# A change to a kernel

A Trainium2 kernel in raw Bass. Each change is traced through the code before it is run; then its result is given, and at the end why.

## The inputs

From the reference program:

~~~python
kernel_name = 'mk_lm_tower_d1_tok_ids1024_r4_e734ad'
~~~

The reference program's inputs, by name, type and shape:

~~~text
x: int32 [64, 256]
L0_tok_embeddings: float32 [50257, 256]
L0_attn_Wq: float32 [256, 256]
L0_attn_bq: float32 [256]
L0_attn_Wk: float32 [256, 256]
L0_attn_bk: float32 [256]
L0_attn_Wv: float32 [256, 256]
L0_attn_bv: float32 [256]
L0_attn_Wo: float32 [256, 256]
L0_attn_bo: float32 [256]
L0_attn_head_mask: float32 [16]
L0_ffn_Ws1: float32 [256, 128]
L0_ffn_Ws2: float32 [128, 256]
L0_ffn_W1: float32 [8, 256, 128]
L0_ffn_W2: float32 [8, 128, 256]
L0_ffn_Wr: float32 [256, 8]
~~~

## The kernel

This version passes the check below. Parts that the changes do not touch are left out, as marked.

~~~python
import concourse.bass as bass
from concourse import mybir
from contextlib import ExitStack
F32 = mybir.dt.float32
F32R = mybir.dt.float32r
BF16 = mybir.dt.bfloat16
I32 = mybir.dt.int32
ALU = mybir.AluOpType
ACT = mybir.ActivationFunctionType
AX = mybir.AxisListType
P = 128
TERMS = [(0, 0), (0, 1), (0, 2), (1, 0), (1, 1), (2, 0)]
PIECES = (3, 2, 1)
EPS = 1e-5
def wait(eng, sem, value):
    if not isinstance(value, int) or value > 0:
        eng.wait_ge(sem, value)
def waits_apart(eng, held, *waits):
    if all(isinstance(value, int) for _, value in waits):
        for sem, value in waits:
            wait(eng, sem, value)
    else:
        waits = [(sem, eng.to_reg(value)) for sem, value in waits]
        eng.wait_ge(*held)
        for sem, value in waits:
            eng.wait_ge(sem, value)
def tower(nc, ids, emb, wq, bq, wk, bk, wv, bv, wo, bo, mask, ws1, ws2, w1, w2, wr, out):
    SEQS, TOK, D = out.shape
    HEADS = 16
    HD = D // HEADS
    CH = TOK // P
    DC = D // P
    HC = P // HD
    GH = 4
    F = ws1.shape[1]
    EXPERTS = wr.shape[1]
    ROWS = len(TERMS) * HD
    SROWS = ROWS + 2
    W = DC * TOK
    ctx = ExitStack()
    with ctx:
        def sb(name, shape, dt=F32):
            return ctx.enter_context(nc.sbuf_tensor(name, shape, dt))
        def bank(name):
            return ctx.enter_context(nc.psum_tensor(name, [P, W], F32))
        def sem(name):
            return ctx.enter_context(nc.semaphore(name))
        parts_dram = nc.dram_tensor("parts_dram", [2, 3, D, TOK], BF16, kind="Internal").ap()
        max_dram = nc.dram_tensor("max_dram", [2, 2, HEADS // 2 * TOK], BF16, kind="Internal").ap()
        sums_dram = nc.dram_tensor("sums_dram", [2, GH, DC * TOK], F32, kind="Internal").ap()
        inv_dram = nc.dram_tensor("inv_dram", [2 * GH, DC * TOK], F32, kind="Internal").ap()
        o_dram = nc.dram_tensor("o_dram", [2, GH, HD, DC * TOK], F32, kind="Internal").ap()
        z_dram = nc.dram_tensor("z_dram", [SEQS, TOK, D], F32, kind="Internal").ap()
# ... lines 54 to 57 left out
        def halves(name, shape):
            return sb(name + "_hi", shape, F32R), sb(name + "_lo", shape, F32R)
# ... lines 60 to 71 left out
        mv = sb("mv", [P, 2 * CH, 2])
        rs = sb("rs", [P, 5, 2 * CH])
        xn = sb("xn", [P, CH, D])
        xT_2 = halves("xT", [P, DC, TOK])
        qk = sb("qk", [P, 2, DC, TOK])
        qk_rest = sb("qk_rest", [P, 2, DC, TOK])
        parts = sb("parts", [P, 2, 3, DC, TOK], BF16)
        stack_q = [sb(f"stack_q{i}", [P, HEADS, TOK], BF16) for i in range(3)]
        stack_k = [sb(f"stack_k{i}", [P, HEADS, TOK], BF16) for i in range(3)]
        stacks = (stack_q, stack_k)
        v = sb("v", [P, 3, CH, HEADS, 2 * HD])
        neg_max = [sb(f"neg_max{u}", [P, P]) for u in range(2)]
# ... lines 84 to 92 left out
        xb = sb("xb", [P, 3, CH, D])
        h1 = sb("h1", [P, CH, D])
        stat2 = sb("stat2", [P, CH, 6])
        z = sb("z", [P, CH, D])
# ... lines 97 to 104 left out
        o_sb = sb("o_sb", [P, CH, D])
        logits = sb("logits", [P, SEQS * CH, EXPERTS])
        gap = sb("gap", [P, SEQS * CH])
        first_w = sb("first_w", [P, 4, SEQS * CH])
        best = sb("best", [P, SEQS * CH])
        prob = sb("prob", [P, SEQS * CH, EXPERTS])
        any_p = sb("any_p", [P, P])
        flag_f = sb("flag_f", [1, 1])
# ... lines 113 to 122 left out
        consts_made = sem("consts_made")
        ones_made, v_ones_made = sem("ones_made"), sem("v_ones_made")
        zeros_made = sem("zeros_made")
        wo_masked = sem("wo_masked")
# ... lines 127 to 130 left out
        xb_done = sem("xb_done")
        ln1_stats = sem("ln1_stats")
        ln_chain = sem("ln_chain")
        xn_done = sem("xn_done")
        xT_ready = sem("xT_ready")
        xT_hi, xT_lo = sem("xT_hi_done"), sem("xT_lo_done")
        q_ready, k_ready, v_ready = sem("q_ready"), sem("k_ready"), sem("v_ready")
        qk_done = sem("qk_done")
        part0_done = sem("part0_done")
        rest_done = [sem("q_rest_done"), sem("k_rest_done")]
        part1_done = sem("part1_done")
        part2_done = sem("part2_done")
        parts_out = [sem("q_parts_out"), sem("k_parts_out")]
        stacked = [sem("q_stacked"), sem("k_stacked")]
# ... lines 145 to 159 left out
        h1_ready, h1_done = sem("h1_ready"), sem("h1_done")
        ln2_stats = sem("ln2_stats")
        z_done = sem("z_done")
        z_out = sem("z_out")
        zT_ready, zT_hi, zT_lo = sem("zT_ready"), sem("zT_hi_done"), sem("zT_lo_done")
        hid_ready, relu_done, hid_done = sem("hid_ready"), sem("relu_done"), sem("hid_done")
        hid_hi, hid_lo = sem("hid_hi_done"), sem("hid_lo_done")
# ... lines 167 to 177 left out
        STEPS = SEQS + 4
        FIRST = 5
        LAST = FIRST + (SEQS - 2 - FIRST) // 3 * 3
        def stages(t):
            return tuple(0 <= t - lag < SEQS for lag in range(5))
        def steps(eng, step):
            for t in range(FIRST):
                step(t, t % 3, stages(t), True)
            with eng.Fori(FIRST, LAST - 2, 3) as t:
                for i in range(3):
                    step(t + i if i else t, (FIRST + i) % 3, (True,) * 5, False)
            for t in range(LAST, STEPS):
                step(t, t % 3, stages(t), True)
        held = (consts_made, CONSTS)
        def each_sequence(eng, body):
            body(0)
            with eng.Fori(1, SEQS) as s:
                body(s)
        def rest(eng, t, which):
            wait(eng, qk_done, 2 * DC * t + DC * (which + 1))
            wait(eng, part0_done, 2 * DC * t + DC * (which + 1))
            wait(eng, part1_done, 2 * t + which - 1)
            wait(eng, part2_done, 2 * t + which - 1)
            eng.tensor_tensor(qk_rest[:, which, :, :], qk[:, which, :, :], parts[:, which, 0, :, :],
                               ALU.subtract).then_inc(rest_done[which], 1)
        def load_max(eng, s, half, turn):
            wait(eng, max_out[half], 16 * (s + 1))
            eng.dma_start(stack_q[turn][ROWS:SROWS, 8 * half:8 * half + 8, :],
                         max_dram[half].rearrange("j (h n) -> j h n", n=TOK)).then_inc(max_in[half], 16)
        block = ctx.enter_context(nc.Block())
        @block.sync
        def _(sp):
            chunks = "(c p) n -> p c n"
            sp.dma_start(ids_sb[:, :], ids).then_inc(ids_in, 16)
            sp.dma_start(wq_sb[:, :, :], wq.rearrange(chunks, p=P)).then_inc(qkv_in, 16)
            sp.dma_start(wk_sb[:, :, :], wk.rearrange(chunks, p=P)).then_inc(qkv_in, 16)
            sp.dma_start(bqk[:, 0:DC], bq).then_inc(qkv_in, 16)
            sp.dma_start(bqk[:, DC:2 * DC], bk).then_inc(qkv_in, 16)
            sp.dma_start(wv_sb[:, :, :], wv.rearrange(chunks, p=P)).then_inc(qkv_in, 16)
            sp.dma_start(bv_sb[:, :], bv.partition_broadcast(P)).then_inc(qkv_in, 16)
# ... lines 218 to 223 left out
            for j in range(3):
                sp.dma_start(wr_sb[:, j, :, 32 * j:32 * j + EXPERTS], wr.rearrange(chunks, p=P)).then_inc(weights_in, 16)
            def step(t, turn, on, edge):
                a, b, c, d, e = on
                if d:
                    s = t - 3
                    waits_apart(sp, held, (oT_done, 2 * s + 2), (sums_in, 16 * s), (o_in, 16 * s))
                    sp.dma_start(sums_dram.rearrange("g i n -> i g n"),
                                 oT[HD::P // GH, :, :, :].rearrange("i g c n -> i g (c n)")).then_inc(sums_out, 16)
# ... lines 233 to 236 left out
                if d:
                    waits_apart(sp, held, (sums_out, 16 * s + 16), (inv_done, s))
                    sp.dma_start(sums[:, :], sums_dram.rearrange("g i (k n) -> (g i k) n", n=HEADS * TOK // P)).then_inc(sums_in, 16)
                if e:
                    wait(sp, z_done, CH * (t - 3))
                    sp.dma_start(z_dram[bass.ds(t - 4, 1), :, :].rearrange("o (c p) n -> p (o c) n", p=P), z[:, :, :]).then_inc(z_out, 16)
                if d:
                    waits_apart(sp, held, (o_out, GH * 16 * s + GH * 16), (o_turned_done, s))
                    sp.dma_start(o_packed[:, :, :].rearrange("p c n -> p (c n)"), o_dram.rearrange("g i r n -> (g i r) n")).then_inc(o_in, 16)
                    waits_apart(sp, held, (inv_done, s + 1), (inv_in, 16 * s))
                    sp.dma_start(inv_dram.rearrange("k (m n) -> (k m) n", n=HEADS * TOK // P), inv_sums[:, :]).then_inc(inv_out, 16)
                def save_parts(which):
                    waits_apart(sp, held, (stacked[which], 16 * len(PIECES) * t), (part2_done, 2 * t + which + 1))
                    sp.dma_start(parts_dram[which].rearrange("k (c p) n -> p k c n", p=P),
                                 parts[:, which, :, :, :]).then_inc(parts_out[which], 16)
                def load_stack(which):
                    waits_apart(sp, held, (parts_out[which], 16 * t + 16), (t_ready, HEADS * (t - 2)))
                    src = parts_dram[which].rearrange("k (d h) n -> d k (h n)", d=HD)
                    dst = stacks[which][turn][:, :, :].rearrange("r h n -> r (h n)")
                    row = 0
                    for part, terms in enumerate(PIECES):
                        rows = src[:, part:part + 1, :].broadcast_to([HD, terms, HEADS * TOK]) if which == 0 else src[:, 0:terms, :]
                        sp.dma_start(dst[row:row + terms * HD, :], rows).then_inc(stacked[which], 16)
                        row += terms * HD
                if a:
# ... lines 262 to 277 left out
            steps(sp, step)
            sp.wait_ge(out_out, 16 * SEQS)
            sp.wait_ge(z_out, 16 * SEQS)
        @block.gpsimd
        def _(pool):
            def constants():
                pool.memset(ident[:, :], 0.0).then_inc(consts_made, 1)
                pool.wait_ge(consts_made, 1)
                pool.affine_select(out=ident[:, :], in_=ident[:, :], compare_op=ALU.not_equal, fill=1.0, base=0,
                                   pattern=[[-1, P]], channel_multiplier=1).then_inc(consts_made, 1)
                pool.memset(minus_half[:, :], -0.5).then_inc(consts_made, 1)
                pool.wait_ge(consts_made, CONSTS)
            def zeros():
                pool.memset(any_p[:, :], 0.0).then_inc(zeros_made, 1)
                pool.memset(wr_sb[:, :, :, :], 0.0).then_inc(zeros_made, 1)
                for u in range(2):
                    pool.memset(neg_max[u][:, :], 0.0).then_inc(zeros_made, 1)
                pool.memset(lgT[:, :], 0.0).then_inc(zeros_made, 1)
            def gather(s, turn):
                wait(pool, x_in, 16 * CH * s)
                pool.tensor_copy(ids_now[:, :], ids_sb[:, bass.ds(CH * s, CH)]).then_inc(ids_picked, 1)
                waits_apart(pool, held, (ids_picked, s + 1), (xb_done, s - 2), (xn_done, CH * (s - 2)))
                for c in range(CH):
                    pool.indirect_dma_start(out=x[:, turn, c, :], out_offset=None, in_=emb,
                                            in_offset=bass.IndirectOffsetOnAxis(ap=ids_now[:, c:c + 1], axis=0)
                                            ).then_inc(x_in, 16)
            def rsqrt(t, of_x, of_h1):
                n = 6 * (t + 1)
                waits = [(ln1_stats, 2 * CH * (t + 2))] if of_x else []
                waits += [(ln2_stats, 2 * CH * (t - 3))] if of_h1 else []
                waits_apart(pool, held, *waits)
                now = slice(0 if of_x else CH, 2 * CH if of_h1 else CH)
                ve, y, yy, f, r = (rs[:, i, now] for i in range(5))
                pool.tensor_scalar(ve, mv[:, now, 1], EPS, None, ALU.add).then_inc(ln_chain, 1)
                wait(pool, ln_chain, n + 1)
                pool.tensor_tensor(y, ve, minus_half[:, now], ALU.pow).then_inc(ln_chain, 1)
                wait(pool, ln_chain, n + 2)
                pool.tensor_tensor(yy, y, y, ALU.mult).then_inc(ln_chain, 1)
                wait(pool, ln_chain, n + 3)
                pool.tensor_tensor(f, yy, ve, ALU.mult).then_inc(ln_chain, 1)
                waits_apart(pool, held, (ln_chain, n + 4))
                pool.tensor_scalar(yy, f, -0.5, 1.5, ALU.mult, ALU.add).then_inc(ln_chain, 1)
                wait(pool, ln_chain, n + 5)
                pool.tensor_tensor(r, y, yy, ALU.mult).then_inc(ln_chain, 1)
            def third_part(t, which):
                wait(pool, part1_done, 2 * t + which + 1)
                wait(pool, parts_out[which], 16 * t)
                wait(pool, rest_done[which], t + 1)
                pool.tensor_tensor(parts[:, which, 2, :, :], qk_rest[:, which, :, :], parts[:, which, 1, :, :],
                                   ALU.subtract).then_inc(part2_done, 1)
            def step(t, turn, on, edge):
                a, b, c, d, e = on
                if b:
                    s = t - 1
                    if edge and t == 1:
                        pool.wait_ge(weights_in, 16 * WEIGHTS)
                    wait(pool, h1_done, s - 2)
                    wait(pool, x_in, 16 * CH * (s + 1))
                    for ch in range(CH):
                        ins = pool.tensor_tensor(xb[:, (turn - 1) % 3, ch, :], x[:, (turn - 1) % 3, ch, :], bo_sb[:, :], ALU.add)
                    ins.then_inc(xb_done, 1)
                rsqrt(t, not edge or t + 1 < SEQS, e)
                if not edge or t + 2 < SEQS:
                    gather(t + 2, (turn + 2) % 3)
                if a:
                    third_part(t, 0)
                    rest(pool, t, 1)
                    third_part(t, 1)
                if e:
                    wait(pool, relu_done, t - 3)
                    wait(pool, hid_lo, t - 4)
                    pool.tensor_tensor(hid[:, :], hid_relu[:, :], hid_relu[:, :], ALU.mult).then_inc(hid_done, 1)
                if d:
                    s = t - 3
                    wait(pool, inv_in, 16 * (s + 1))
                    wait(pool, o_in, 16 * (s + 1))
                    wait(pool, o_hi, s)
                    pool.tensor_tensor(o_turned[:, :, :], o_packed[:, :, :], inv_wide[:, :, :], ALU.mult).then_inc(o_turned_done, 1)
                if e:
                    wait(pool, hid_hi, t - 3)
                    wait(pool, hid_done, t - 3)
                    wait(pool, y_ready, t - 4)
                    pool.tensor_tensor(hid_2[1][:, :], hid[:, :], hid_2[0][:, :].bitcast(F32), ALU.subtract).then_inc(hid_lo, 1)
                if d:
                    wait(pool, o_hi, t - 2)
                    wait(pool, o_turned_done, t - 2)
                    wait(pool, h1_ready, t - 3)
                    pool.tensor_tensor(o_2[1][:, :, :], o_turned[:, :, :], o_2[0][:, :, :].bitcast(F32), ALU.subtract).then_inc(o_lo, 1)
            constants()
            pool.wait_ge(ids_in, 16)
            gather(0, 0)
            gather(1, 1)
            zeros()
            rsqrt(-1, True, False)
            steps(pool, step)
        @block.scalar
        def _(act):
            act.wait_ge(qkv_in, 16 * QKV)
            act.wait_ge(consts_made, CONSTS)
            for w, w_2 in ((wq_sb, wq_2), (wk_sb, wk_2), (wv_sb, wv_2)):
                act.activation(w_2[0][:, :, :], w[:, :, :], ACT.Copy).then_inc(qkv_hi, 1)
            def first_max_part(s, half):
                wait(act, max_turned, 2 * s + half + 1)
                wait(act, max_out[half], 16 * s)
                act.activation(max_parts[half][:, 0, :], g_bank[1][0:HEADS, 0:P], ACT.Copy).then_inc(max_hi, 1)
            def save_max(s, half):
                wait(act, max_lo, 2 * s + half + 1)
                act.dma_start(max_dram[half].rearrange("j (r q) -> r j q", q=P), max_parts[half][:, :, :]).then_inc(max_out[half], 16)
            def take_output(s, pair):
                wait(act, pv_ready, 4 * s + 2 * pair + 2)
                wait(act, sums_out, 16 * s)
                wait(act, o_out, GH * 16 * s)
                act.activation(oT[:, :, pair, :], o_bank[pair][:, :].rearrange("p (g n) -> p g n", g=2),
                               ACT.Copy).then_inc(oT_done, 1)
            def take_qk(s, which, bank):
                wait(act, (q_ready, k_ready)[which], s + 1)
                wait(act, rest_done[which], s)
                wait(act, part2_done, 2 * s + which - 1)
                wait(act, parts_out[which], 16 * s)
                for ch in range(DC):
                    for dst, done in ((qk[:, which, ch, :], qk_done), (parts[:, which, 0, ch, :], part0_done)):
                        act.activation(dst, bank[:, ch * TOK:(ch + 1) * TOK], ACT.Identity,
                                       bias=bqk[:, which * DC + ch:which * DC + ch + 1]).then_inc(done, 1)
            def step(t, turn, on, edge):
                a, b, c, d, e = on
                if edge and t == 1:
                    act.wait_ge(wo_masked, DC)
                    act.activation(wo_2[0][:, :, :], wo_sb[:, :, :], ACT.Copy).then_inc(w_hi, 1)
# ... lines 406 to 408 left out
                for h in range(HEADS):
                    if h == 0 and a:
                        wait(act, xT_ready, t + 1)
                        wait(act, v_ready, t)
                        act.activation(xT_2[0][:, :, :], g_bank[0][:, :].rearrange("p (c n) -> p c n", c=DC), ACT.Copy).then_inc(xT_hi, 1)
# ... lines 414 to 436 left out
                    if h == 6 and e:
                        wait(act, zT_ready, t - 3)
                        wait(act, lg_ready, t - 4)
                        act.activation(zT_2[0][:, :, :], g_bank[0][:, :].rearrange("p (c n) -> p c n", c=DC), ACT.Copy).then_inc(zT_hi, 1)
# ... lines 441 to 448 left out
                    if h == 11 and e:
                        wait(act, lg_ready, t - 3)
                        at = 32 * ((turn + 1) % 3)
                        if edge and t == 4:
                            act.wait_ge(zeros_made, ZEROS)
                        if turn == 2:
                            wait(act, lg_turned, t - 2)
                        act.activation(lgT[at:at + 32, :], g_bank[0][at:at + 32, 0:TOK], ACT.Copy).then_inc(lg_done, 1)
                    if h == 3 and c:
                        save_max(t - 2, 1)
# ... lines 459 to 462 left out
            steps(act, step)
            act.wait_ge(gap_done, SEQS + 2)
            act.activation(first_w[:, 0, :], gap[:, :], ACT.Exp).then_inc(route_exp, 1)
            act.wait_ge(flag_done, 1)
            flag = act.value_load(flag_i[0:1, 0:1], min_val=0, max_val=1)
            with act.If(flag > 0):
                def route_one(s):
                    act.wait_ge(e_zT_ready, s + 1)
                    act.activation(zT[:, :, :], g_bank[0][:, :].rearrange("p (c n) -> p c n", c=DC), ACT.Copy).then_inc(e_zT_done, 1)
                    for e in range(EXPERTS):
                        act.wait_ge(e_hid_ready, s * EXPERTS + (e + 1))
                        act.activation(hid_relu[:, :], g_bank[1][:, 0:TOK], ACT.Relu).then_inc(e_relu_done, 1)
                        act.wait_ge(e_relu_done, s * EXPERTS + (e + 1))
                        act.activation(hid[:, :], hid_relu[:, :], ACT.Square).then_inc(e_hid_done, 1)
                each_sequence(act, route_one)
        @block.vector
        def _(dve):
            for i in range(3):
                dve.memset(v[:, i, :, :, HD:2 * HD], 1.0).then_inc(v_ones_made, 1)
            dve.wait_ge(consts_made, CONSTS)
            def statistics(src, s, stat, at, stats, chain):
                wait(dve, ln_chain, chain)
                for ch in range(CH):
                    dve.bn_stats(stat[:, ch, :], src[:, ch, :]).then_inc(stats, 1)
                for ch in range(CH):
                    waits_apart(dve, held, (stats, 2 * CH * s + ch + 1))
                    dve.bn_aggr(mv[:, at + ch, :], stat[:, ch, :]).then_inc(stats, 1)
            def norm(dst, src, s, at, stats, chain, done):
                wait(dve, ln_chain, chain)
                wait(dve, stats, 2 * CH * (s + 1))
                for ch in range(CH):
                    dve.tensor_scalar(dst[:, ch, :], src[:, ch, :], mv[:, at + ch, 0:1], rs[:, 4, at + ch:at + ch + 1],
                                      ALU.subtract, ALU.mult).then_inc(done, 1)
            def norm_x_1(s, turn):
                wait(dve, x_in, 16 * CH * (s + 1))
                statistics(x[:, turn, :, :], s, stat1, 0, ln1_stats, 6 * s)
            def norm_x_2(s, turn):
                wait(dve, xT_ready, s)
                norm(xn, x[:, turn, :, :], s, 0, ln1_stats, 6 * (s + 1), xn_done)
            def second_max_part(s, half):
                wait(dve, max_hi, 2 * s + half + 1)
                dve.tensor_tensor(max_parts[half][:, 1, :], g_bank[1][0:HEADS, 0:P], max_parts[half][:, 0, :],
                                  ALU.subtract).then_inc(max_lo, 1)
            def step(t, turn, on, edge):
                a, b, c, d, e = on
                if edge and t == 2:
                    dve.wait_ge(w_hi, 4)
                    for w, (hi, lo) in ((wo_sb[:, :, :], (x[:, :, :] for x in wo_2)), (ws1_sb[:, :, :], (x[:, :, :] for x in ws1_2)),
                                        (ws2_sb[:, :], (x[:, :] for x in ws2_2)),
                                        (wr_sb[:, :, :, :].rearrange("p j c n -> p (j c n)"),
                                         (x[:, :, :, :].rearrange("p j c n -> p (j c n)") for x in wr_2))):
                        dve.tensor_tensor(lo, w, hi.bitcast(F32), ALU.subtract).then_inc(w_lo, 1)
                if edge and t == 1:
                    dve.wait_ge(zeros_made, ZEROS)
                    dve.wait_ge(weights_in, 16 * WEIGHTS)
                    for ch in range(DC):
                        dve.tensor_scalar(wo_sb[:, ch, :], wo_raw[:, ch, :], mask_sb[:, ch:ch + 1], None, ALU.mult).then_inc(wo_masked, 1)
                for h in range(HEADS):
                    if h == 11 and b:
                        second_max_part(t - 1, 0)
                    if edge and t == 0 and h in (6, 8, 12):
                        dve.memset(stack_k[(6, 8, 12).index(h)][ROWS:SROWS, :, :], 1.0).then_inc(ones_made, 1)
                    if h == 1 and a:
                        wait(dve, xT_hi, t + 1)
                        wait(dve, v_ready, t)
                        dve.tensor_tensor(xT_2[1][:, :, :], g_bank[0][:, :].rearrange("p (c n) -> p c n", c=DC),
                                          xT_2[0][:, :, :].bitcast(F32), ALU.subtract).then_inc(xT_lo, 1)
                    if b:
                        n = HEADS * (t - 1) + h
                        half = h // 8
                        wait(dve, s_ready, n + 1)
                        wait(dve, max_turned, 2 * (t - 1) + half - 1)
                        at = (h % 8) * CH
                        dve.tensor_reduce(neg_max[half][:, at:at + CH], s_bank[h % 2][:, :].rearrange("p (c n) -> p c n", c=CH),
                                          AX.X, ALU.max, negate=True).then_inc(max_done, 1)
                    if h == 0 and e:
                        s = t - 4
                        wait(dve, h1_ready, s + 1)
                        wait(dve, xb_done, s + 1)
                        wait(dve, y_done, s)
                        dve.tensor_tensor(h1[:, :, :], g_bank[1][:, :].rearrange("p (c n) -> p c n", c=CH),
                                          xb[:, (turn - 4) % 3, :, :], ALU.add).then_inc(h1_done, 1)
                    if h == 2 and c:
                        second_max_part(t - 2, 1)
                    if h == 1 and e:
                        wait(dve, h1_done, t - 3)
                        statistics(h1[:, :, :], t - 4, stat2, CH, ln2_stats, 6 * (t + 1))
                    if h == 4 and e:
                        wait(dve, zT_ready, t - 4)
                        wait(dve, z_out, 16 * (t - 4))
                        norm(z, h1[:, :, :], t - 4, CH, ln2_stats, 6 * (t + 2), z_done)
                    if h == 7 and e:
                        wait(dve, zT_hi, t - 3)
                        wait(dve, lg_ready, t - 4)
                        dve.tensor_tensor(zT_2[1][:, :, :], g_bank[0][:, :].rearrange("p (c n) -> p c n", c=DC),
                                          zT_2[0][:, :, :].bitcast(F32), ALU.subtract).then_inc(zT_lo, 1)
                    for which in range(2):
                        if h == (5, 7)[which] and a:
                            if which == 0:
                                rest(dve, t, 0)
                            wait(dve, rest_done[which], t + 1)
                            wait(dve, parts_out[which], 16 * t)
                            dve.tensor_copy(parts[:, which, 1, :, :], qk_rest[:, which, :, :]).then_inc(part1_done, 1)
                    if h == 6 and d:
                        s = t - 3
                        wait(dve, sums_in, 16 * (s + 1))
                        wait(dve, inv_out, 16 * s)
                        dve.reciprocal(inv_sums[:, :], sums[:, :]).then_inc(inv_done, 1)
                    if h == 8 and a:
                        wait(dve, v_ready, t + 1)
                        wait(dve, pv_ready, 4 * (t - 2))
                        for ch in range(CH):
                            ins = dve.tensor_tensor(v[:, turn, ch, :, 0:HD],
                                                    g_bank[1][:, ch * D:(ch + 1) * D].rearrange("p (h e) -> p h e", e=HD),
                                                    bv_sb[:, :].rearrange("p (h e) -> p h e", e=HD), ALU.add)
                        ins.then_inc(v_done, 1)
                    if h == 12 and e and turn == 1:
                        s = t - 4
                        waits_apart(dve, held, (lg_turned, s + 3))
                        have = range(2, 3) if edge and t == 4 else range(3)
                        for j in have:
                            for ch in range(CH):
                                ins = dve.max(top[:, j, ch, :], g_bank[0][:, ch * P + 32 * j:ch * P + 32 * j + EXPERTS])
                        ins.then_inc(top_done, 3)
                        j, n = have[0], len(have)
                        kept = bass.ds(CH * (s + 1 - n), CH * n)
                        dve.tensor_copy(logits[:, kept, :].rearrange("p (j c) e -> p j c e", c=CH),
                                        g_bank[0][:, 0:CH * P].rearrange("p (c j e) -> p j c e", c=CH, j=P // 32)[:, j:3, :, 0:EXPERTS]
                                        ).then_inc(lg_kept, 3)
                        wait(dve, top_done, s + 3)
                        dve.tensor_tensor(gap[:, kept].rearrange("p (j c) -> p j c", c=CH), top[:, j:3, :, 1], top[:, j:3, :, 0],
                                          ALU.subtract).then_inc(gap_done, 3)
                    if h == 10 and (not edge or t + 1 < SEQS):
                        norm_x_2(t + 1, (turn + 1) % 3)
                    if h == 13 and (not edge or t + 2 < SEQS):
                        norm_x_1(t + 2, (turn + 2) % 3)
                    if h == 14 and e:
                        wait(dve, y_ready, t - 3)
                        wait(dve, out_out, 16 * (t - 4))
                        dve.tensor_tensor(o_sb[:, :, :], g_bank[0][:, :].rearrange("p (c n) -> p c n", c=CH), h1[:, :, :],
                                          ALU.add).then_inc(y_done, 1)
            norm_x_1(0, 0)
            for w, w_2 in ((wq_sb, wq_2), (wk_sb, wk_2), (wv_sb, wv_2)):
                dve.wait_ge(qkv_hi, 3)
                dve.tensor_tensor(w_2[1][:, :, :], w[:, :, :], w_2[0][:, :, :].bitcast(F32), ALU.subtract).then_inc(qkv_lo, 1)
            norm_x_2(0, 0)
            norm_x_1(1, 1)
            steps(dve, step)
            n = [0]
            def link(ins):
                n[0] += 1
                ins.then_inc(route, 1)
                dve.wait_ge(route, n[0])
            dve.wait_ge(route_exp, 1)
            link(dve.tensor_scalar(first_w[:, 1, :], first_w[:, 0, :], 1.0, None, ALU.add))
            link(dve.reciprocal(first_w[:, 2, :], first_w[:, 1, :]))
            link(dve.tensor_scalar(first_w[:, 3, :], first_w[:, 2, :], 1.0, None, ALU.is_ge))
            link(dve.tensor_reduce(any_p[:, 0:1], first_w[:, 3, :], AX.X, ALU.max))
            dve.wait_ge(flag_turned, 1)
            link(dve.tensor_reduce(flag_f[:, :], g_bank[0][0:1, 0:P], AX.X, ALU.max))
            dve.tensor_copy(flag_i[:, :], flag_f[:, :]).then_inc(flag_done, 1)
            dve.wait_ge(flag_done, 1)
            flag = dve.value_load(flag_i[0:1, 0:1], min_val=0, max_val=1)
            with dve.If(flag > 0):
                link(dve.tensor_reduce(best[:, :], logits[:, :, :], AX.X, ALU.max))
                link(dve.tensor_tensor(prob[:, :, :], logits[:, :, :],
                                       best[:, :].unsqueeze(2).broadcast_to([P, SEQS * CH, EXPERTS]), ALU.is_ge))
                link(dve.tensor_tensor(prob[:, :, :], prob[:, :, :],
                                       first_w[:, 3, :].unsqueeze(2).broadcast_to([P, SEQS * CH, EXPERTS]), ALU.mult))
                def route_one(s):
                    dve.wait_ge(e_o_in, s * 16 + 16)
                    for e in range(EXPERTS):
                        dve.wait_ge(e_y_ready, s * EXPERTS + (e + 1))
                        for ch in range(CH):
# ... lines 637 to 641 left out
                            dve.scalar_tensor_tensor(out=o_sb[:, ch, :], in0=g_bank[0][:, ch * D:(ch + 1) * D],
                                                     scalar=weight[:, ch:ch + 1], in1=o_sb[:, ch, :],
                                                     op0=ALU.mult, op1=ALU.add).then_inc(e_added, 1)
                each_sequence(dve, route_one)
            assert n[0] == ROUTE
        @block.tensor
        def _(pe):
            pe.wait_ge(consts_made, CONSTS)
            pe.wait_ge(qkv_lo, 3)
            def turn_tile(bank, src, last_sem):
                for dc in range(DC):
                    for ch in range(CH):
                        at = dc * TOK + ch * P
                        ins = pe.transpose(bank[:, at:at + P], src[:, ch, dc * P:(dc + 1) * P], ident[:, :])
                ins.then_inc(last_sem, 1)
            def product(out, left, right, chunks):
                passes = [(l, r, chunk) for l, r in ((0, 0), (1, 0), (0, 1)) for chunk in range(chunks)]
                for n, (l, r, chunk) in enumerate(passes):
                    ins = pe.matmul(out, left(l, chunk), right(r, chunk), start=(n == 0), stop=(n == len(passes) - 1))
                return ins
            def project_turned(out, w_2, src_2, m=0):
                return product(out, lambda i, dc: w_2[i][:, dc, m * P:(m + 1) * P], lambda i, dc: src_2[i][:, dc, :], DC)
            def project(bank, src_2, w_2, ch):
                return product(bank[:, ch * D:(ch + 1) * D], lambda i, dc: src_2[i][:, dc, ch * P:(ch + 1) * P],
                               lambda i, dc: w_2[i][:, dc, :], DC)
            def scores(s, h, turn):
                if h == 0:
                    for done in stacked:
                        wait(pe, done, 16 * len(PIECES) * (s + 1))
                wait(pe, max_done, HEADS * s + h - 1)
                for ch in range(CH):
                    ins = pe.matmul(s_bank[h % 2][:, ch * TOK:(ch + 1) * TOK],
                                    stack_q[turn][0:ROWS, h, ch * P:(ch + 1) * P], stack_k[turn][0:ROWS, h, :],
                                    start=True, stop=True)
                ins.then_inc(s_ready, 1)
            def scores_turned(s, h, turn):
                if h % 8 == 0:
                    wait(pe, max_in[h // 8], 16 * (s + 1))
                wait(pe, exp_done, HEADS * s + h - 1)
                for ch in range(CH):
                    ins = pe.matmul(t_bank[h % 2][:, ch * TOK:(ch + 1) * TOK],
                                    stack_k[turn][0:SROWS, h, ch * P:(ch + 1) * P], stack_q[turn][0:SROWS, h, :],
                                    start=True, stop=True)
                ins.then_inc(t_ready, 1)
            def attend(s, g, turn):
                wait(pe, exp_done, HEADS * s + GH * (g + 1))
                wait(pe, oT_done, 2 * s + g // 2 - 1)
                if g == 0:
                    wait(pe, v_done, s + 1)
                at = (g % 2) * TOK
                for ch in range(CH):
                    for i in range(GH):
                        h = GH * g + i
                        ins = pe.matmul(o_bank[g // 2][32 * i:32 * i + 32, at:at + TOK], v[:, turn, ch, h, :],
                                        probs[:, h % 8, ch, :], start=(ch == 0), stop=(ch == CH - 1),
                                        skip_group_check=True)
                ins.then_inc(pv_ready, 1)
            def turn_max(s, half):
                wait(pe, max_done, HEADS * s + 8 * (half + 1))
                pe.transpose(g_bank[1][:, 0:P], neg_max[half][:, :], ident[:, :]).then_inc(max_turned, 1)
            def step(t, turn, on, edge):
                a, b, c, d, e = on
                b0, b1 = g_bank
                if edge and t == 2:
                    pe.wait_ge(ones_made, 3)
                    pe.wait_ge(v_ones_made, 3)
                if edge and t == 3:
                    pe.wait_ge(w_lo, 4)
                for h in range(HEADS):
                    if b:
                        scores(t - 1, h, (turn - 1) % 3)
                    if h == 0:
                        wait(pe, y_done, t - 4)
                        if edge:
                            wait(pe, part0_done, 2 * DC * min(t, SEQS))
                        if a:
                            wait(pe, xn_done, CH * (t + 1))
                            turn_tile(b0, xn, xT_ready)
                    if c:
                        scores_turned(t - 2, h, (turn - 2) % 3)
                    if h == 1:
                        if d:
                            attend(t - 3, 3, turn)
                        wait(pe, h1_done, t - 3)
                        if edge:
                            wait(pe, max_lo, min(2 * t - 3, 2 * SEQS))
                            wait(pe, v_done, min(t, SEQS))
                        if c:
                            turn_max(t - 2, 1)
# ... lines 731 to 741 left out
                    if h == 5 and e:
                        if a:
                            wait(pe, part0_done, 2 * DC * t + DC)
                        wait(pe, z_done, CH * (t - 3))
                        turn_tile(b0, z, zT_ready)
                    if h in (7, 8) and a:
                        wait(pe, part0_done, 2 * DC * (t + 1))
                        ins = project(b1, xT_2, wv_2, h - 7)
                        if h == 8:
# ... lines 751 to 790 left out
            steps(pe, step)
            pe.wait_ge(lg_kept, SEQS + 2)
            pe.wait_ge(route, 4)
            pe.transpose(g_bank[0][:, 0:P], any_p[:, :], ident[:, :]).then_inc(flag_turned, 1)
# ... lines 795 to 817 left out
        def _(sp):
            sp.wait_ge(flag_done, 1)
            flag = sp.value_load(flag_i[0:1, 0:1], min_val=0, max_val=1)
            with sp.If(flag > 0):
                for ch in range(DC):
                    sp.dma_start(w1_sb[:, ch, :, :], w1[:, ch * P:(ch + 1) * P, :].rearrange("e p f -> p e f")).then_inc(e_w_in, 16)
                sp.dma_start(w2_sb[:, :, :], w2.rearrange("e f n -> f e n")).then_inc(e_w_in, 16)
                def route_one(s):
                    wait(sp, e_zT_ready, s)
                    sp.dma_start(z[:, :, :], z_dram[bass.ds(s, 1), :, :].rearrange("o (c p) n -> p (o c) n", p=P)).then_inc(e_z_in, 16)
                    wait(sp, e_out, s * 16)
                    sp.dma_start(o_sb[:, :, :], out[bass.ds(s, 1), :, :].rearrange("o (c p) n -> p (o c) n", p=P)).then_inc(e_o_in, 16)
                    sp.wait_ge(e_added, (s + 1) * (EXPERTS * CH))
                    sp.dma_start(out[bass.ds(s, 1), :, :].rearrange("o (c p) n -> p (o c) n", p=P), o_sb[:, :, :]).then_inc(e_out, 16)
                each_sequence(sp, route_one)
                sp.wait_ge(e_out, SEQS * 16)
QKV = 6
WEIGHTS = 8
CONSTS = 3
ZEROS = 5
ROUTE = 8
_ORDER = ["ids", "emb", "wq", "bq", "wk", "bk", "wv", "bv", "wo", "bo", "mask", "ws1", "ws2", "w1", "w2", "wr"]
def kernel(x, L0_tok_embeddings, L0_attn_Wq, L0_attn_bq, L0_attn_Wk, L0_attn_bk, L0_attn_Wv, L0_attn_bv,
# ... lines 841 to 851 left out
    data = {
        "ids": c(np.asarray(x).reshape(-1, 128).T),
        "emb": c(np.asarray(L0_tok_embeddings)),
        "wq": c(np.asarray(L0_attn_Wq)[by_place].T), "wk": c(np.asarray(L0_attn_Wk)[by_place].T),
        "wv": c(np.asarray(L0_attn_Wv).T), "wo": c(np.asarray(L0_attn_Wo).T),
        "bq": c(np.asarray(L0_attn_bq)[by_place].reshape(-1, 128).T), "bk": c(np.asarray(L0_attn_bk)[by_place].reshape(-1, 128).T),
# ... lines 858 to 864 left out
    for name in _ORDER:
        arrays[f"in_{name}"] = data[name]
        args.append(nc.dram_tensor(f"in_{name}", data[name].shape, mb.dt.from_np(data[name].dtype), kind="ExternalInput").ap())
    out = nc.dram_tensor("out_0", (seqs, tok, d), mb.dt.float32, kind="ExternalOutput").ap()
# ... lines 869 to 872 left out
~~~

## The check

Each version is built for the chip and then run in the instruction-level simulator with its race detector on. The run must end, and the outputs must be finite and agree with the reference within bounds. A version can fail by a data race, a semaphore race, a deadlock, NaN or inf, wrong values, a read of memory that it has not written, or a refusal by the build. The simulator fills memory that was never written with NaN and refuses most reads of bytes that still belong to an earlier tile.

## Change 1, to the kernel above

~~~diff
--- before.py
+++ after.py
@@ -193,13 +193,6 @@
             body(0)
             with eng.Fori(1, SEQS) as s:
                 body(s)
-        def rest(eng, t, which):
-            wait(eng, qk_done, 2 * DC * t + DC * (which + 1))
-            wait(eng, part0_done, 2 * DC * t + DC * (which + 1))
-            wait(eng, part1_done, 2 * t + which - 1)
-            wait(eng, part2_done, 2 * t + which - 1)
-            eng.tensor_tensor(qk_rest[:, which, :, :], qk[:, which, :, :], parts[:, which, 0, :, :],
-                               ALU.subtract).then_inc(rest_done[which], 1)
         def load_max(eng, s, half, turn):
             wait(eng, max_out[half], 16 * (s + 1))
             eng.dma_start(stack_q[turn][ROWS:SROWS, 8 * half:8 * half + 8, :],
@@ -319,6 +312,11 @@
                 pool.tensor_scalar(yy, f, -0.5, 1.5, ALU.mult, ALU.add).then_inc(ln_chain, 1)
                 wait(pool, ln_chain, n + 5)
                 pool.tensor_tensor(r, y, yy, ALU.mult).then_inc(ln_chain, 1)
+            def norm_x(s, turn):
+                waits_apart(pool, held, (ln1_stats, 2 * CH * (s + 1)), (ln_chain, 6 * (s + 1)), (xT_ready, s))
+                for ch in range(CH):
+                    pool.tensor_scalar(xn[:, ch, :], x[:, turn, ch, :], mv[:, ch, 0:1], rs[:, 4, ch:ch + 1],
+                                       ALU.subtract, ALU.mult).then_inc(xn_done, 1)
             def third_part(t, which):
                 wait(pool, part1_done, 2 * t + which + 1)
                 wait(pool, parts_out[which], 16 * t)
@@ -341,8 +339,14 @@
                     gather(t + 2, (turn + 2) % 3)
                 if a:
                     third_part(t, 0)
-                    rest(pool, t, 1)
                     third_part(t, 1)
+                if not edge or t + 1 < SEQS:
+                    norm_x(t + 1, (turn + 1) % 3)
+                if edge and t == 0:
+                    pool.wait_ge(xn_done, CH * 2)
+                    for i in range(1, 3):
+                        pool.memset(stack_k[i][ROWS:SROWS, :, :], 1.0).then_inc(ones_made, 1)
+                    pool.wait_ge(ones_made, 3)
                 if e:
                     wait(pool, relu_done, t - 3)
                     wait(pool, hid_lo, t - 4)
@@ -366,9 +370,10 @@
             constants()
             pool.wait_ge(ids_in, 16)
             gather(0, 0)
-            gather(1, 1)
             zeros()
             rsqrt(-1, True, False)
+            norm_x(0, 0)
+            gather(1, 1)
             steps(pool, step)
         @block.scalar
         def _(act):
@@ -479,6 +484,7 @@
         def _(dve):
             for i in range(3):
                 dve.memset(v[:, i, :, :, HD:2 * HD], 1.0).then_inc(v_ones_made, 1)
+            dve.memset(stack_k[0][ROWS:SROWS, :, :], 1.0).then_inc(ones_made, 1)
             dve.wait_ge(consts_made, CONSTS)
             def statistics(src, s, stat, at, stats, chain):
                 wait(dve, ln_chain, chain)
@@ -487,18 +493,25 @@
                 for ch in range(CH):
                     waits_apart(dve, held, (stats, 2 * CH * s + ch + 1))
                     dve.bn_aggr(mv[:, at + ch, :], stat[:, ch, :]).then_inc(stats, 1)
-            def norm(dst, src, s, at, stats, chain, done):
-                wait(dve, ln_chain, chain)
-                wait(dve, stats, 2 * CH * (s + 1))
+            def rest(t, which):
+                wait(dve, qk_done, 2 * DC * t + DC * (which + 1))
+                wait(dve, part0_done, 2 * DC * t + DC * (which + 1))
+                wait(dve, part1_done, 2 * t + which - 1)
+                wait(dve, part2_done, 2 * t + which - 1)
+                dve.tensor_tensor(qk_rest[:, which, :, :], qk[:, which, :, :], parts[:, which, 0, :, :],
+                                   ALU.subtract).then_inc(rest_done[which], 1)
+            def norm_h1(s, t):
+                wait(dve, zT_ready, s)
+                wait(dve, z_out, 16 * s)
+                wait(dve, ln_chain, 6 * (t + 2))
+                wait(dve, ln2_stats, 2 * CH * (s + 1))
                 for ch in range(CH):
-                    dve.tensor_scalar(dst[:, ch, :], src[:, ch, :], mv[:, at + ch, 0:1], rs[:, 4, at + ch:at + ch + 1],
-                                      ALU.subtract, ALU.mult).then_inc(done, 1)
+                    dve.tensor_scalar(z[:, ch, :], h1[:, ch, :], mv[:, CH + ch, 0:1], rs[:, 4, CH + ch:CH + ch + 1],
+                                      ALU.subtract, ALU.mult).then_inc(z_done, 1)
             def norm_x_1(s, turn):
                 wait(dve, x_in, 16 * CH * (s + 1))
+                wait(dve, xn_done, CH * s)
                 statistics(x[:, turn, :, :], s, stat1, 0, ln1_stats, 6 * s)
-            def norm_x_2(s, turn):
-                wait(dve, xT_ready, s)
-                norm(xn, x[:, turn, :, :], s, 0, ln1_stats, 6 * (s + 1), xn_done)
             def second_max_part(s, half):
                 wait(dve, max_hi, 2 * s + half + 1)
                 dve.tensor_tensor(max_parts[half][:, 1, :], g_bank[1][0:HEADS, 0:P], max_parts[half][:, 0, :],
@@ -520,8 +533,6 @@
                 for h in range(HEADS):
                     if h == 11 and b:
                         second_max_part(t - 1, 0)
-                    if edge and t == 0 and h in (6, 8, 12):
-                        dve.memset(stack_k[(6, 8, 12).index(h)][ROWS:SROWS, :, :], 1.0).then_inc(ones_made, 1)
                     if h == 1 and a:
                         wait(dve, xT_hi, t + 1)
                         wait(dve, v_ready, t)
@@ -548,9 +559,7 @@
                         wait(dve, h1_done, t - 3)
                         statistics(h1[:, :, :], t - 4, stat2, CH, ln2_stats, 6 * (t + 1))
                     if h == 4 and e:
-                        wait(dve, zT_ready, t - 4)
-                        wait(dve, z_out, 16 * (t - 4))
-                        norm(z, h1[:, :, :], t - 4, CH, ln2_stats, 6 * (t + 2), z_done)
+                        norm_h1(t - 4, t)
                     if h == 7 and e:
                         wait(dve, zT_hi, t - 3)
                         wait(dve, lg_ready, t - 4)
@@ -558,8 +567,7 @@
                                           zT_2[0][:, :, :].bitcast(F32), ALU.subtract).then_inc(zT_lo, 1)
                     for which in range(2):
                         if h == (5, 7)[which] and a:
-                            if which == 0:
-                                rest(dve, t, 0)
+                            rest(t, which)
                             wait(dve, rest_done[which], t + 1)
                             wait(dve, parts_out[which], 16 * t)
                             dve.tensor_copy(parts[:, which, 1, :, :], qk_rest[:, which, :, :]).then_inc(part1_done, 1)
@@ -592,8 +600,6 @@
                         wait(dve, top_done, s + 3)
                         dve.tensor_tensor(gap[:, kept].rearrange("p (j c) -> p j c", c=CH), top[:, j:3, :, 1], top[:, j:3, :, 0],
                                           ALU.subtract).then_inc(gap_done, 3)
-                    if h == 10 and (not edge or t + 1 < SEQS):
-                        norm_x_2(t + 1, (turn + 1) % 3)
                     if h == 13 and (not edge or t + 2 < SEQS):
                         norm_x_1(t + 2, (turn + 2) % 3)
                     if h == 14 and e:
@@ -605,7 +611,6 @@
             for w, w_2 in ((wq_sb, wq_2), (wk_sb, wk_2), (wv_sb, wv_2)):
                 dve.wait_ge(qkv_hi, 3)
                 dve.tensor_tensor(w_2[1][:, :, :], w[:, :, :], w_2[0][:, :, :].bitcast(F32), ALU.subtract).then_inc(qkv_lo, 1)
-            norm_x_2(0, 0)
             norm_x_1(1, 1)
             steps(dve, step)
             n = [0]
~~~

### Trace

**Step 1. Hunks in order.**
- `rest(eng, t, which)` leaves the shared scope.
- Pool gains `norm_x`: it reads `x`, `mv` and `rs[:, 4]`, writes `xn`, and increments `xn_done`.
- Pool `step`: `rest(pool, t, 1)` is gone and `norm_x(t + 1)` follows the third parts. At t=0 it waits on `xn_done`, sets rows ROWS:SROWS of `stack_k[1]` and `stack_k[2]`, and waits for `ones_made` 3.
- Pool prologue: `gather(1, 1)` moves behind `norm_x(0, 0)`.
- Vector prologue: memset of `stack_k[0]` rows.
- Vector: `rest` and `norm_h1` become local. `norm_x_1` gains `wait(dve, xn_done, CH * s)`. `norm_x_2` goes.
- Vector `step`: the three `ones_made` memsets, `norm_x_2` at h=10 and the direct `norm` call go. `rest(t, which)` runs at h=5 and h=7.
- Vector prologue: `norm_x_2(0, 0)` goes.

**Step 2. Start-up order: does it close a cycle?** Pool issues `gather(0, 0)`, `zeros()`, then `rsqrt(-1)`, which waits for `ln1_stats` 2·CH. Vector supplies it in `norm_x_1(0, 0)`, needing `x_in` 16·CH from gather 0, and `xn_done` 0, which is skipped. `rsqrt(-1)` leaves `ln_chain` at 6. `norm_x(0, 0)` waits for `ln1_stats` 2·CH, `ln_chain` 6 and `xT_ready` 0, then takes `xn_done` to CH. `gather(1, 1)` follows. Vector meanwhile computes the qkv low parts, which need only Scalar. Its `norm_x_1(1, 1)` needs `x_in` 32·CH, `xn_done` CH and `ln_chain` 6, all supplied. Pool's `rsqrt(0)` then needs `ln1_stats` 4·CH, supplied. No cycle here.

**Step 3. First step.** PE waits for `xn_done` CH, turns `xn`, and raises `xT_ready` to 1. Vector at h=5 does `rest(0, 0)` and the copy, `part1_done` 1. At h=7 it does the same for k, `part1_done` 2. Pool's `third_part(0, 0)` and `third_part(0, 1)` follow. `norm_x(1, 1)` waits for `ln1_stats` 4·CH, `ln_chain` 12 and `xT_ready` 1. `rsqrt(0)` has n=6 and ends at 12. `xn_done` becomes 2·CH, so `pool.wait_ge(xn_done, CH * 2)` passes. Vector at h=13 waits in `norm_x_1(2)` for `xn_done` 2·CH, which comes from Pool work that needs nothing of Vector after h=7.

**Step 4. Middle step t: can Pool and Vector block each other?** Pool's `norm_x(t + 1)` waits for `ln1_stats` 2·CH(t+2), already demanded by `rsqrt(t)`. It waits for `ln_chain` 6(t+2), the end of that same `rsqrt(t)`. It waits for `xT_ready` t+1, raised by PE at h=0 of step t. `third_part(t, 1)` already depends on projections from that `xT`, so this adds no later dependence. The `e` and `d` work behind it serves PE later in step t. Vector's h=13 wait needs only Pool's earlier chain: `h1_done` from Vector h=0, `ln2_stats` from h=1, `part1_done` from h=7. Vector's h=7 `rest` needs the same `qk_done` that its old wait on `rest_done[1]` needed indirectly. Scalar and PE placements of the projections are partly left out, but that demand existed at the same h=7 point.

**Step 5. `xn` and `x` hazards.** Writing `xn` for s waits for `xT_ready` s, the completed turn of s-1. PE reads after `xn_done` CH(t+1). `gather(t + 2)` overwrites slot (t+2)%3 = (t-1)%3. It waits for `xb_done` t and `xn_done` CH·t, covering both Pool readers of sequence t-1. The Vector statistics read is covered because `norm_x` waited for its `ln1_stats`. `norm_x` has no `x_in` wait, but Vector reached that count only after `wait(dve, x_in, 16 * CH * (s + 1))`. The load is ordered through it.

**Step 6. `mv`, `rs`, `stat1`.** With the reader on Pool, could Vector overwrite `mv[:, 0:CH]` early? `norm_x_1(t+2)` writes after `xn_done` CH(t+2), when `norm_x(t+1)` has completed; its `ln_chain` 6(t+2) wait covers the `rsqrt(t)` read. `rs[:, 4, 0:CH]` is rewritten by `rsqrt(t+1)`, gated by `ln1_stats` 2·CH(t+3), whose Vector producer followed that same `xn_done` wait. So Pool's own read is finished. The removed Vector wait on `ln1_stats` had also ordered the old `bn_aggr` read of `stat1` before the next `bn_stats`. The new `xn_done` wait carries that, since `norm_x` waited for those aggregates. When the x half is off, `now` starts at CH and misses the x columns. `norm_x(SEQS - 1)` is the last call, in step SEQS-2, after `rsqrt(SEQS - 2)` with `of_x` true.

**Step 7. Consecutive Pool instructions.** The Trainium skill's GPSIMD engine reference warns that consecutive Pool instructions are no barrier between its cores. `norm_x` reads `rs[:, 4]` from the last `rsqrt` instruction, but only after `ln_chain` 6(s+1), its completion. Closed by that wait.

**Step 8. `rest` on Vector.** `rest(t, 1)` overwrites `qk_rest[:, 1]`, last read by Vector's copy and Pool's `third_part(t-1, 1)`. The waits are `part1_done` 2t and `part2_done` 2t, exactly both. For which=0 they are 2t-1, covering the q pieces of t-1. The copy then waits for `rest_done[which]` t+1. `third_part` waits for `part1_done` 2t+which+1 and `rest_done`. Scalar still waits for `rest_done` before refilling `qk`. Increments of `rest_done[1]` now come from Vector and keep their values.

**Step 9. `ones_made`.** Two engines increment it: Vector once, Pool twice. Is a wait ambiguous? Every wait is for 3, the total, so all three must have landed. Vector's memset stands before any wait, so Pool cannot hang. Rows 96:98 are disjoint from `load_stack`, whose pieces cover 6·HD = ROWS rows. `scores` reads rows below ROWS, while `scores_turned` starts behind PE's t=2 wait for 3.

**Step 10. z path and legality.** `norm_h1` has the old waits: `zT_ready` s, `z_out` 16s, `ln_chain` 6(t+2), `ln2_stats` 2·CH(s+1). It uses the columns `CH + ch`. Step t+1's `rsqrt` waits for `ln2_stats`, whose producing statistics wait for `h1_done` t-2; that `h1` comes through PE, which consumed the turned `z` after `z_done`. Thus the read of `rs` is also ordered across engines. `norm_x` operands are all SBUF fp32 with two [P, 1] scalars of one dtype; no PSUM reaches Pool. No buffer grows. Printed callers of the removed `norm_x_2` and shared `rest` are all replaced.

**Step 11. Weighing.** No fault found. The riskiest new access is Pool reading `mv` and `x` while Vector prepares the next statistics; `wait(dve, xn_done, CH * s)` closes it. Residual doubt lies in the Pool form with two pointer scalars and in the omitted Scalar and PE lines. The forecast is a pass.

Verdict before the run: it passes the check (chance of passing: 86 in 100).

### Result

The version passed the check.

## Why change 1 passed

A near version failed with a data race:

~~~text
RaceCondition: Serialization hazard (Pool instruction with Q7 core 6 writing SBUF partitions 96-111 then Pool instruction with Q7 core 0 writing SBUF partitions 96-111): the earlier instruction is Pool instruction #40 and engine Pool is only synchronized with Pool instructions through #34 when the current instruction issues; two Q7 cores both reading, or both writing, the same 16 SBUF partitions at the same time can corrupt data and hang the Pool engine (seen on trn2 hardware). Make the Pool engine wait for the earlier instruction's completion before it issues the current one.
Earlier instruction:
[cut]
~~~

From that version to this one:

~~~diff
--- before.py
+++ after.py
@@ -344,6 +344,8 @@
                     norm_x(t + 1, (turn + 1) % 3)
                 if edge and t == 0:
+                    pool.wait_ge(xn_done, CH * 2)
                     for i in range(1, 3):
                         pool.memset(stack_k[i][ROWS:SROWS, :, :], 1.0).then_inc(ones_made, 1)
+                    pool.wait_ge(ones_made, 3)
                 if e:
                     wait(pool, relu_done, t - 3)
~~~

The most fragile place is the pair of Pool memsets on `stack_k[i][ROWS:SROWS, :, :]`. In `attend`, a `2 * HD` wide operand fills a 32-row output, so HD is 16, `ROWS` is 96 and the memsets start at partition 96. Pool's Q7 cores are counted from an operand's start partition, so core 0 writes 96-111 there. `norm_x` starts at partition 0, so its core 6 writes 96-111 of `xn`.

The message gives the deciding rule: two cores both writing (or both reading) the same 16 partitions at the same time is a hazard, even for different buffers. The near version issued the memsets straight after `norm_x(1, 1)`. Its "core 6 writing" then "core 0 writing" likely names the last `norm_x` write and the first memset.

`pool.wait_ge(xn_done, CH * 2)` holds the memsets until both `norm_x` calls complete. `pool.wait_ge(ones_made, 3)` guards the other side. The total is one Vector and two Pool increments, so both memsets have finished before the next Pool compute instruction, whose core 6 would again write 96-111. Removing only that second wait is not run. The two memsets write different buffers and use the same core for the same partitions, so they need no wait between them.

On a chip. No chip run of this version is shown, and a pass in the simulator leaves that open.

The trace in hindsight. The forecast was right, but for an incomplete reason: the Q7 core overlap was never examined. Step 3 treats `pool.wait_ge(xn_done, CH * 2)` only as a wait that passes. Step 7 considers core-to-core order only for the `rs` read. Step 9 checks the memsets for count and for rows 96:98 against `load_stack`, not for which core serves them. Step 11 is false in "The riskiest new access is Pool reading `mv` and `x`": the riskiest are the two memsets starting at partition 96, closed by the waits on `xn_done` and `ones_made`. The recounted semaphore values of steps 2 to 10 hold. Steps 3, 4 and 10 lean partly on omitted PE or Scalar lines. The pass settles, for the build and simulator, the doubt over two pointer scalars on Pool and the omitted lines.

To carry over. When a Pool instruction starting at a nonzero partition is placed among ones starting at 0, work out which Q7 core serves each 16 partitions, and check for a completion wait both before and after it, even if the buffers differ.
